# A change to a kernel

A Trainium2 kernel in raw Bass. Each change is traced through the code before it is run; then its result is given, and at the end why.

## The inputs

From the reference program:

~~~python
kernel_name = 'mk_macaron_d1_jaxref_r8_e05bc9'
~~~

The reference program's inputs, by name, type and shape:

~~~text
L0_attn_x: float32 [2, 1024, 128]
L0_attn_Wq: float32 [128, 1024]
L0_attn_Wk: float32 [128, 1024]
L0_attn_Wv: float32 [128, 1024]
L0_attn_W_pre_th: float32 [16, 16]
L0_attn_W_post_th: float32 [16, 16]
L0_attn_mem_k: float32 [16, 4, 64]
L0_attn_mem_v: float32 [16, 4, 64]
L0_attn_head_scale_params: float32 [1, 16, 1, 1]
L0_attn_Wg: float32 [128, 1024]
L0_attn_bg: float32 [1024]
L0_attn_Wo: float32 [1024, 128]
L0_ffn_w_gate: float32 [352, 128]
L0_ffn_w_up: float32 [352, 128]
L0_ffn_w_down: float32 [128, 352]
~~~

## The kernel

This version passes the check below. Parts that the changes do not touch are left out, as marked.

~~~python
from contextlib import ExitStack
import concourse.bass as bass
from concourse import mybir
ALU = mybir.AluOpType
ACT = mybir.ActivationFunctionType
F32 = mybir.dt.float32
BF16 = mybir.dt.bfloat16
U32 = mybir.dt.uint32
AX_X = mybir.AxisListType.X
P = 128
BANK = 512
NEG = -3.0e38
# ... lines 13 to 15 left out
TOPK = 64
QK_SCALE = 10.0
DIRECT_UNITS = 2
AIM = 55
# ... lines 20 to 25 stand in the diff
    return [(a, min(step, width - a)) for a in range(0, width, step)]
def chunks(width):
    return [(a, min(P, width - a)) for a in range(0, width, P)]
class Counter:
    def __init__(self, engine, sem):
        self.engine, self.sem, self.n = engine, sem, 0
    def mark(self, instruction):
        self.n += 1
        instruction.then_inc(self.sem, 1)
        return self.n
    def after(self, value):
        self.engine.wait_ge(self.sem, value)
    def link(self, instruction):
        self.after(self.mark(instruction))
def quantise_scale(link, v, src, amax, scale, rscale):
    link(v.tensor_reduce(amax, src, AX_X, ALU.max, apply_absolute_value=True))
# ... lines 42 to 45 left out
    link(v.scalar_tensor_tensor(out=level, in0=a, scalar=3.5, in1=level, op0=ALU.is_gt, op1=ALU.add))
    link(v.scalar_tensor_tensor(out=level, in0=a, scalar=2.5, in1=level, op0=ALU.is_gt, op1=ALU.add))
    link(v.tensor_scalar(tmp, a, 1.75, None, ALU.is_gt))
    for mid in (1.25, 0.75, 0.25):
        link(v.scalar_tensor_tensor(out=tmp, in0=a, scalar=mid, in1=tmp, op0=ALU.is_gt, op1=ALU.add))
    link(v.scalar_tensor_tensor(out=level, in0=tmp, scalar=0.5, in1=level, op0=ALU.mult, op1=ALU.add))
def macaron_kernel(nc, x, wq, wk, wv, wpreT, wpostT, mem_k, mem_v, head_scale, wg, bg, wo,
                   w_gate, w_up, w_down, z_table, step_table, out):
    B, N, D = x.shape
    H = wpreT.shape[0]
    HD = wq.shape[1]
    DH = HD // H
    MEM = mem_k.shape[0]
    I = w_gate.shape[0]
    NT = N // P
    PAIRS = H // 2
    J = N + MEM
    UNITS = N // 64
    G = 8
# ... lines 65 to 70 stand in the diff
    all_sems = []
    with ExitStack() as ctx:
        def sb(stack, name, shape, dt=F32):
            return stack.enter_context(nc.sbuf_tensor(name, shape, dt))
        def ps(stack, name, shape, dt=F32):
            return stack.enter_context(nc.psum_tensor(name, shape, dt))
        def sem(name):
            s = nc.alloc_semaphore(name)
            all_sems.append(s)
# ... lines 80 to 86 stand in the diff
        mix_pre = sb(ctx, "mix_pre", [P, P])
        mix_post = sb(ctx, "mix_post", [P, P])
        row_sel = sb(ctx, "row_sel", [G, P], BF16)
        row_mask = sb(ctx, "row_mask", [G, G, 64], BF16)
        x_sb = sb(ctx, "x_sb", [P, NT, D])
        setup_weights(nc, ctx, sb, ps, sem, ident, mix_pre, mix_post, row_sel, row_mask, wpreT, wpostT,
                      w_gate, w_up, w_down, w_gu_dram, w_dn_dram, I, ICH, BLK_X, BLK_H, G, H)
        first_loop_sem = len(all_sems)
        def layer_norm(v, link, rows, stats, mv, std, rstd, xn, var_ready, std_ready):
            for t in rows:
                ins = v.bn_stats(stats[:, t, :], x_sb[:, t, :])
            link(ins)
            for t in rows:
                ins = v.bn_aggr(mv[:, t, :], stats[:, t, :])
            link(ins)
            v.tensor_scalar(std[:, :], mv[:, :, 1], LN_EPS, None, ALU.add).then_inc(var_ready, 1)
            nc.vector.wait_ge(std_ready, 1)
            link(v.reciprocal(rstd[:, :], std[:, :]))
            for t in rows:
                ins = v.tensor_scalar(xn[:, t, :], x_sb[:, t, :], mv[:, t, 0:1], rstd[:, t:t + 1],
                                      ALU.subtract, ALU.mult)
            return ins
        def ffn(b, phase):
            first, final = phase == 0, phase == 1
            nm = f"f{phase}_"
            with ExitStack() as f:
                w_gu = sb(f, nm + "w_gu", [P, 2 * I])
                w_dn = sb(f, nm + "w_dn", [P, len(ICH), P])
                stats = sb(f, nm + "stats", [P, NT, 6])
                mv = sb(f, nm + "mv", [P, NT, 2])
# ... lines 117 to 174 left out
                def _(dve):
# ... lines 176 to 181 left out
                    def quantise(k, src, dst, n):
# ... lines 183 to 189 left out
                        v.tensor_tensor(xs[:, 0:n].rearrange("p (n e) -> p n e", e=QBLOCK), s3,
                                        rscale[:, 0:blocks].unsqueeze(2).to_broadcast([P, blocks, QBLOCK]),
                                        ALU.mult).then_inc(scaled, 1)
# ... lines 193 to 197 left out
                    for k in range(NT // HB):
                        for t in range(HB * k, HB * (k + 1)):
# ... lines 200 to 204 left out
                            ins.then_inc(hid_done, 1)
# ... lines 206 to 275 left out
                        def turn(t):
                            if t >= 2:
                                pe.wait_ge(hqT_ready, t - 1)
                            else:
                                pe.wait_ge(xqT_ready, 2)
                            for c, (a0, m) in enumerate(ICH):
                                o = (t % HB) * I + a0
                                ins = te.transpose(tp[0:m, t % 2, c * P:(c + 1) * P], hq[:, o:o + m], ident[:, :])
                            ins.then_inc(hT_ready, 1)
# ... lines 285 to 297 left out
        def project(b, kT, v_sb):
            with ExitStack() as f:
# ... lines 300 to 399 left out
                def _(act):
# ... lines 401 to 418 left out
                    for n, (kind, c, m) in enumerate(tiles):
                        act.wait_ge(proj_ready, n + 1)
                        if kind == "v":
                            a.activation(v_sb[0:m, c, :], proj[0:m, n % 2, :], ACT.Copy).then_inc(proj_read, 1)
# ... lines 423 to 438 left out
                def _(pe):
                    te = nc.tensor
                    pe.wait_ge(xn_ready, 1)
                    for t in range(NT):
                        ins = te.transpose(turned[:, t // 4, (t % 4) * P:(t % 4 + 1) * P], xn[:, t, :], ident[:, :])
                        if t % 4 == 3:
                            ins.then_inc(xnT_ready, 1)
# ... lines 446 to 456 left out
                    def turn(k):
                        kind, c, m = tiles[normed[k]]
                        pe.wait_ge(rows_ready, k + 1)
                        if k >= 2:
                            pe.wait_ge(turned_read, k - 1)
                        for p in range(PAIRS):
                            ins = te.transpose(turned[:, k % 2, p * P:p * P + m], rows_n[0:m, k % 2, p * P:(p + 1) * P],
                                               ident[0:m, 0:m])
                        ins.then_inc(turned_ready, 1)
                    for n, (kind, c, m) in enumerate(tiles):
# ... lines 467 to 481 left out
                        ins.then_inc(proj_ready, 1)
# ... lines 483 to 486 left out
        def attention(b, kT, v_sb):
            with ExitStack() as f:
                SLOTS = 5
# ... lines 490 to 496 left out
                mixed = sb(f, "a_mixed", [P, MIXED, J])
                probs = sb(f, "a_probs", [P, PROBS, J])
                above = sb(f, "a_above", [P, 2, J], BF16)
                unused = sb(f, "a_unused", [P, J], BF16)
                attnT = sb(f, "a_attnT", [P, AT_SLOTS, H, 64])
                top = sb(f, "a_top", [P, TOPK])
                top16 = sb(f, "a_top16", [P, 16])
# ... lines 504 to 508 left out
                stats = sb(f, "a_stats", [P, SMALL, 6])
                mv = sb(f, "a_mv", [P, SMALL, 2])
                sigma = sb(f, "a_sigma", [P, SMALL])
                negstep = sb(f, "a_negstep", [P, SMALL])
                t0 = sb(f, "a_t0", [P, SMALL])
                negt = sb(f, "a_negt", [P, 3, SMALL])
                negt_short = sb(f, "a_negt_short", [P, SMALL], BF16)
                base = sb(f, "a_base", [P, 2, SMALL])
# ... lines 517 to 523 left out
                rtotal = sb(f, "a_rtotal", [P, SMALL])
                post = sb(f, "a_post", [P, 2, P])
                qk_ps = ps(f, "a_qk_ps", [P, 2, BANK])
                mix_ps = ps(f, "a_mix_ps", [P, 2, BANK])
                at_ps = ps(f, "a_at_ps", [P, 2, BANK])
                pv_ps = ps(f, "a_pv_ps", [P, PAIRS, 64])
                o_ps = ps(f, "a_o_ps", [P, BANK])
# ... lines 531 to 537 stand in the diff
                qk_ready = sem("a_qk_ready")
                qk_staged = sem("a_qk_staged")
                written = [sem(f"a_written{k}") for k in range(2)]
                gathered = [sem(f"a_gathered{k}") for k in range(SLOTS)]
                mix_ready = sem("a_mix_ready")
                mix_copied = sem("a_mix_copied")
                max_ready = sem("a_max_ready")
                spread_ready = sem("a_spread_ready")
                threshold = [sem(f"a_threshold{k}") for k in range(3)]
                counted = [sem(f"a_counted{k}") for k in range(3)]
# ... lines 548 to 551 left out
                exp_ready = sem("a_exp_ready")
                probs_ready = sem("a_probs_ready")
                rtotal_ready = sem("a_rtotal_ready")
# ... lines 555 to 561 stand in the diff
                added = sem("a_added")
                width = [MEM + 64 * (u + 1) for u in range(UNITS)]
                npiece = [len(pieces(wd)) for wd in width]
                T = UNITS * G
                FIRST = DIRECT_UNITS * G
                def qk_count(u, p):
                    return sum(npiece[:u]) * PAIRS + npiece[u] * (p + 1)
                def mix_count(t):
                    return sum(npiece[:t // G]) * G + npiece[t // G] * (t % G + 1)
                slot0 = [sum(len(chunks(wd)) for wd in width[:u]) for u in range(UNITS)]
                def at_slot(u, c):
                    return (slot0[u] + c) % AT_SLOTS
                def banks(u):
                    cs = [(c, a0, m) for c, (a0, m) in enumerate(chunks(width[u]))]
                    return [cs[k:k + 4] for k in range(0, len(cs), 4)]
                def runs(u, bank):
                    out = []
                    for j, (c, a0, m) in enumerate(bank):
                        if out and m == P and at_slot(u, c) == at_slot(u, c - 1) + 1:
                            out[-1][1] += 1
                        else:
                            out.append([j, 1, at_slot(u, c), m])
                    return out
# ... lines 585 to 603 stand in the diff
                    u = (s - lag) // G - 1
                    return u if (s - lag) % G == G - 1 and 0 <= u < UNITS - 1 else None
                STEPS = END + 4
                block = f.enter_context(nc.Block())
                @block.sync
                def _(sp):
                    sp.dma_start(w_o[:, :, :], wo.rearrange("(a p) n -> p a n", p=P)).then_inc(consts_in, 16)
# ... lines 611 to 629 stand in the diff
                        if g == 0:
                            for k in range(2):
# ... lines 632 to 656 stand in the diff
                        if u is not None and u + 1 < UNITS:
                            load_gates(u + 1)
                @block.gpsimd
                def _(pool):
                    g = nc.gpsimd
                    steps = Counter(pool, pool_step)
                    steps.link(g.memset(q_diag[:, :, :], 0.0))
                    g.memset(ones[:, :], 1.0)
                    for r in range(16):
                        ins = g.memset(rank_iota[:, r:r + 1], float(r))
                    ins.then_inc(zeroed, 1)
                    pool.wait_ge(consts_in, 48)
                    def cell(x, t):
                        return x[:, t % SMALL:t % SMALL + 1]
                    def first_threshold(t):
                        pool.wait_ge(spread_ready, t - FIRST + 1)
                        steps.link(g.tensor_tensor(cell(negstep, t), cell(sigma, t), step_tab[:, t:t + 1], ALU.mult))
# ... lines 674 to 689 stand in the diff
                                                   cell(base[:, 1], t), ALU.mult, ALU.add))
                        g.tensor_copy(cell(negt[:, 2], t), cell(negt_short, t)).then_inc(threshold[2], 1)
                    def rank_below(t):
# ... lines 693 to 714 stand in the diff
                    steps = Counter(dve, dve_step)
# ... lines 716 to 721 stand in the diff
                    def eight_at_a_time(t, src, scratch, ordered):
                        for r in range(TOPK // 8):
                            eight = top[:, 8 * r:8 * r + 8]
                            ordered(v.max(eight, src))
                            if r < TOPK // 8 - 1:
                                ordered(v.match_replace(out=scratch, in_to_replace=eight, in_values=src, imm_value=GONE))
                            src = scratch
                        return v.tensor_copy(cell(kth, t), top[:, TOPK - 1:TOPK])
                    def again_if_missed(t):
                        wd = width[t // G]
                        dve.wait_ge(hits_copied, t - FIRST + 1)
                        rows_found = v.value_load(hits[0:1, t % SMALL:t % SMALL + 1], min_val=0, max_val=P)
                        with v.If(rows_found != P):
                            v.drain()
                            eight_at_a_time(t, mixed[:, t % MIXED, 0:wd], probs[:, (t + 1) % PROBS, 0:wd],
                                            lambda ins: v.drain())
                            v.drain()
                    def mask(t):
                        wd = width[t // G]
                        dve.wait_ge(kth_ready, t + 1)
                        dve.wait_ge(exp_ready, t + 1)
                        v.scalar_tensor_tensor(out=probs[:, t % PROBS, 0:wd], in0=mixed[:, t % MIXED, 0:wd],
                                               scalar=cell(kth, t), in1=probs[:, t % PROBS, 0:wd],
                                               op0=ALU.is_ge, op1=ALU.mult, accum_out=cell(total, t)).then_inc(probs_ready, 1)
# ... lines 746 to 753 stand in the diff
                            dve.wait_ge(mix_copied, mix_count(new))
# ... lines 755 to 795 stand in the diff
                            place_made = steps.mark(v.tensor_scalar(
# ... lines 797 to 803 stand in the diff
                                                   in1=top16[:, :], op0=ALU.mult, op1=ALU.mult,
# ... lines 805 to 816 stand in the diff
                        dve.wait_ge(o_ready, u + 1)
                        o = 64 * (u % 2)
                        rows = x_sb[o:o + 64, u // 2, :]
                        v.tensor_tensor(rows, o_ps[o:o + 64, 0:D], rows, ALU.add).then_inc(added, 1)
                    dve.wait_ge(zeroed, 1)
# ... lines 822 to 828 stand in the diff
                def _(act):
                    a = nc.scalar
# ... lines 831 to 848 stand in the diff
                            copied[0] += 1
                    def count(t, k):
                        wd = width[t // G]
                        act.wait_ge(threshold[k], t - FIRST + 1)
                        if k == 2 and t >= 2:
                            act.wait_ge(kth_ready, t - 1)
                        out = above[:, t % 2, 0:wd] if k == 2 else unused[:, 0:wd]
                        a.activation(out, mixed[:, t % MIXED, 0:wd], ACT.Sign, bias=cell(negt[:, k], t),
                                     scale=1.0 + 2.0 ** -23 if k == 2 else 1.0,
                                     accum_out=cell(signs[:, k], t)).then_inc(counted[k], 1)
                    def exponentials(t):
                        wd = width[t // G]
                        act.wait_ge(max_ready, t + 1)
                        act.wait_ge(kth_ready, t + 1)
                        if t >= 1:
                            act.wait_ge(probs_ready, t)
                        a.activation(probs[:, t % PROBS, 0:wd], mixed[:, t % MIXED, 0:wd], ACT.Exp,
                                     bias=cell(negmax, t)).then_inc(exp_ready, 1)
# ... lines 867 to 879 stand in the diff
                                    attnT[0:m, sl:sl + k, :, g:64:G],
                                    at_ps[0:m, turned[0] % 2, j * P:(j + k) * P].rearrange(
                                        "p (c h i) -> p c h i", c=k, h=H), ACT.Copy)
                            ins.then_inc(at_copied, 1)
# ... lines 884 to 928 stand in the diff
                            masked = lo < a0 + n
                            o = mix_ps[:, mixes[0] % 2, :]
                            ins = te.matmul(o[:, 0:n], mix_pre[:, :], regrouped[:, t % SLOTS, a0:a0 + n],
                                            start=True, stop=not masked)
                            if masked:
                                ins = te.matmul(o[:, lo - a0:n], row_sel[:, :], row_mask[:, g, lo - diag:a0 + n - diag],
                                                start=False, stop=True)
                            ins.then_inc(mix_ready, 1)
                            mixes[0] += 1
                    def sum_hits(t):
                        pe.wait_ge(kth_ready, t + 1)
                        if t > FIRST:
                            pe.wait_ge(hits_copied, t - FIRST)
                        if projected[0]:
# ... lines 943 to 952 stand in the diff
                                ins = te.matmul(at_ps[0:m, turned[0] % 2, j * P:(j + 1) * P],
# ... lines 954 to 974 stand in the diff
                            pe.wait_ge(hits_copied, min(s - 3, T - 1) - FIRST + 1)
                        projected[0] = u + 1
                        if u >= 1:
                            pe.wait_ge(added, u)
                        o = 64 * (u % 2)
                        for p in range(PAIRS):
                            ins = te.matmul(o_ps[o:o + 64, 0:D], gate_u[:, p, :], w_o[:, p, :],
                                            start=(p == 0), stop=(p == PAIRS - 1))
                        ins.then_inc(o_ready, 1)
                    pe.wait_ge(consts_in, 48)
# ... lines 985 to 1015 stand in the diff
                kT = sb(kv, "kT", [P, PAIRS, J])
                v_sb = sb(kv, "v_sb", [P, KC, HD])
                project(b, kT, v_sb)
                attention(b, kT, v_sb)
# ... lines 1020 to 1022 left out
def setup_weights(nc, ctx, sb, ps, sem, ident, mix_pre, mix_post, row_sel, row_mask, wpreT, wpostT,
                  w_gate, w_up, w_down, w_gu_dram, w_dn_dram, I, ICH, BLK_X, BLK_H, G, H):
    NCH = len(ICH)
    with ExitStack() as f:
# ... lines 1027 to 1047 left out
        turned = sem("s_turned")
# ... lines 1049 to 1052 left out
        def _(sp):
            sp.wait_ge(zeroed, 3)
            for k, src in enumerate((w_gate, w_up)):
                for c, (a0, m) in enumerate(ICH):
                    sp.dma_start(nat[0:m, NCH * k + c, :], src[a0:a0 + m, :]).then_inc(loaded, 16)
# ... lines 1058 to 1069 left out
        def _(pool):
# ... lines 1071 to 1079 left out
            g.affine_select(out=rs, in_=rs, compare_op=ALU.not_equal, fill=1.0, base=0,
                            pattern=[[0, H], [-1, G]], channel_multiplier=1).then_inc(consts, 1)
# ... lines 1082 to 1084 left out
        def _(dve):
# ... lines 1086 to 1089 left out
            v.memset(mix_post[:, :], 0.0).then_inc(zeroed, 1)
# ... lines 1091 to 1094 left out
            v.tensor_tensor(xs[:, :].rearrange("p (n e) -> p n e", e=QBLOCK), n3,
                            rscale[:, :].unsqueeze(2).to_broadcast([P, nb, QBLOCK]), ALU.mult).then_inc(scaled, 1)
# ... lines 1097 to 1101 left out
            v.tensor_tensor(wqz[:, :], level[:, :], sign[:, :], ALU.mult).then_inc(quantised, 1)
        @block.scalar
        def _(act):
# ... lines 1105 to 1109 left out
            for k in range(2):
                act.wait_ge(turned, k + 1)
                a.activation(wT[:, k, 0:I], tp[:, k, 0:I], ACT.Copy).then_inc(copied, 1)
            act.wait_ge(turned, 3)
# ... lines 1114 to 1117 left out
        def _(pe):
# ... lines 1119 to 1121 left out
            for k in range(2):
# ... lines 1123 to 1125 left out
                ins.then_inc(turned, 1)
# ... lines 1127 to 1129 left out
            ins.then_inc(turned, 1)
# ... lines 1131 to 1141 left out
    step = np.zeros((P, rows // groups), np.float32)
# ... lines 1143 to 1175 left out
~~~

## The check

Each version is built for the chip and then run in the instruction-level simulator with its race detector on. The run must end, and the outputs must be finite and agree with the reference within bounds. A version can fail by a data race, a semaphore race, a deadlock, NaN or inf, wrong values, a read of memory that it has not written, or a refusal by the build. The simulator fills memory that was never written with NaN and refuses most reads of bytes that still belong to an earlier tile.

## Change 1, to the kernel above

~~~diff
--- before.py
+++ after.py
@@ -20,6 +20,7 @@
 DAMPING = 0.7
 SAMPLE = 256
 QBLOCK = 16
+EVERY, HEAD, TAIL = slice(None), slice(None, 1), slice(1, None)
 def pieces(width):
     n = -(-width // BANK)
     step = -(-width // (4 * n)) * 4
@@ -65,6 +66,7 @@
     KC = len(chunks(J))
     BLK_X = D // QBLOCK
     BLK_H = I // QBLOCK
+    SCORE_SLOTS = 3
     HB = 4
     ICH = chunks(I)
     assert D == P and 2 * DH == P and H * G == P
@@ -80,7 +82,7 @@
             return s
         q_dram = nc.dram_tensor("q_scratch", (UNITS, P, PAIRS, 64), F32, kind="Internal").ap()
         gate_dram = nc.dram_tensor("gate_scratch", (P, PAIRS, N), F32, kind="Internal").ap()
-        s_dram = nc.dram_tensor("score_scratch", (2, PAIRS, P, N + MEM), F32, kind="Internal").ap()
+        s_dram = nc.dram_tensor("score_scratch", (SCORE_SLOTS, PAIRS, P, N + MEM), F32, kind="Internal").ap()
         w_gu_dram = nc.dram_tensor("w_gu_scratch", (P, 2 * I), F32, kind="Internal").ap()
         w_dn_dram = nc.dram_tensor("w_dn_scratch", (P, len(ICH), P), F32, kind="Internal").ap()
         ident = sb(ctx, "ident", [P, P])
@@ -531,7 +533,7 @@
                 hits_ps = o_ps[0:1, 2 * P:2 * P + 1]
                 consts_in = sem("a_consts_in")
                 zeroed = sem("a_zeroed")
-                q_in = sem("a_q_in")
+                q_in = [sem(f"a_q_in{k}") for k in range(2)]
                 gate_in = sem("a_gate_in")
                 dve_step = sem("a_dve_step")
                 pool_step = sem("a_pool_step")
@@ -555,7 +557,6 @@
                 post_ready = sem("a_post_ready")
                 at_ready = sem("a_at_ready")
                 at_copied = sem("a_at_copied")
-                at_done = sem("a_at_done")
                 pv_ready = sem("a_pv_ready")
                 gated = sem("a_gated")
                 o_ready = sem("a_o_ready")
@@ -585,19 +586,24 @@
                 nbank = [len(banks(u)) for u in range(UNITS)]
                 def at_count(t):
                     return sum(nbank[:t // G]) * G + nbank[t // G] * (t % G + 1)
-                def next_pairs(t):
-                    u, g = divmod(t, G)
-                    return (u + 1, range(2 * g, 2 * g + 2)) if g < 4 and u + 1 < UNITS else (u, ())
+                def pair_of(s):
+                    u, p = divmod(s + 4, G)
+                    return u + 1, p
                 END = T + 4
-                def crowded(u):
-                    return len(chunks(width[u])) + len(chunks(width[u - 1])) > AT_SLOTS
-                def value_pairs(s):
+                def value_chunks(s):
                     u, g = divmod(s, G)
                     if s >= T:
-                        return UNITS - 1, range(PAIRS) if s == END else ()
-                    if u >= 1 and crowded(u):
-                        return u - 1, range(PAIRS) if g == 4 else ()
-                    return u - 1, range(2 * (g - 4), 2 * (g - 4) + 2) if g >= 4 and u >= 1 else ()
+                        return UNITS - 1, (chunks_of(UNITS - 1) if s == END else ())
+                    if u == 0 or g < 4:
+                        return u - 1, ()
+                    n = len(chunks(width[u - 1]))
+                    first = max(-(-n // 4), n + len(chunks(width[u])) - AT_SLOTS)
+                    cuts = [0] + [first + (n - first) * k // 3 for k in range(4)]
+                    return u - 1, range(cuts[g - 4], cuts[g - 3])
+                def chunks_of(u):
+                    return range(len(chunks(width[u])))
+                def values_count(u):
+                    return slot0[u] + len(chunks(width[u]))
                 def after_values(s, lag):
                     if s == END + lag:
                         return UNITS - 1
@@ -611,19 +617,22 @@
                     sp.dma_start(z_tab[:, :], z_table).then_inc(consts_in, 16)
                     sp.dma_start(step_tab[:, :], step_table).then_inc(consts_in, 16)
                     sp.wait_ge(zeroed, 1)
-                    def load_queries(u):
+                    def load_queries(u, half):
+                        pairs = slice(4 * half, 4 * half + 4)
                         if u >= 1:
-                            sp.wait_ge(qk_ready, qk_count(u - 1, PAIRS - 1))
+                            sp.wait_ge(qk_ready, qk_count(u - 1, 4 * half + 3))
                         for k in range(2):
-                            sp.dma_start(q_diag[64 * k:64 * k + 64, :, 64 * k:64 * k + 64],
-                                         q_dram[u, 64 * k:64 * k + 64]).then_inc(q_in, 16)
+                            sp.dma_start(q_diag[64 * k:64 * k + 64, pairs, 64 * k:64 * k + 64],
+                                         q_dram[u, 64 * k:64 * k + 64, pairs]).then_inc(q_in[half], 16)
                     def load_gates(u):
                         if u >= 1:
                             sp.wait_ge(o_ready, u)
                         sp.dma_start(gate_u[:, :, :], gate_dram[:, :, 64 * u:64 * u + 64]).then_inc(gate_in, 16)
                     def write_scores(u, p):
+                        if p == 0 and u >= SCORE_SLOTS:
+                            sp.wait_ge(mix_ready, mix_count(G * (u - SCORE_SLOTS + 1) - 1))
                         sp.wait_ge(qk_staged, qk_count(u, p))
-                        sp.dma_start(s_dram[u % 2, p, :, 0:width[u]], stage[:, p % 2, 0:width[u]]).then_inc(
+                        sp.dma_start(s_dram[u % SCORE_SLOTS, p, :, 0:width[u]], stage[:, p % 2, 0:width[u]]).then_inc(
                             written[p % 2], 16)
                     def read_group(t):
                         u, g = divmod(t, G)
@@ -632,25 +641,26 @@
                                 sp.wait_ge(written[k], 64 * (u + 1))
                         if t >= SLOTS:
                             sp.wait_ge(mix_ready, mix_count(t - SLOTS))
-                        rows = s_dram[u % 2].rearrange("a (k g) j -> (a k) g j", g=G)
+                        rows = s_dram[u % SCORE_SLOTS].rearrange("a (k g) j -> (a k) g j", g=G)
                         sp.dma_start(regrouped[:, t % SLOTS, 0:width[u]], rows[:, g, 0:width[u]]).then_inc(
                             gathered[t % SLOTS], 16)
-                    load_queries(0)
+                    def after_pair(u, p):
+                        write_scores(u, p)
+                        if p % 4 == 3 and u + 1 < UNITS:
+                            load_queries(u + 1, p // 4)
+                    load_queries(0, 0)
+                    load_queries(0, 1)
                     load_gates(0)
                     for p in range(PAIRS):
-                        write_scores(0, p)
-                    load_queries(1)
+                        after_pair(0, p)
                     for t in range(SLOTS - 1):
                         read_group(t)
+                    for p in range(4):
+                        after_pair(1, p)
                     for s in range(STEPS):
-                        u, todo = next_pairs(s) if s < T else (0, ())
-                        if len(todo):
-                            if todo[0] == 0 and u >= 2:
-                                sp.wait_ge(mix_ready, mix_count(G * (u - 1) - 1))
-                            for p in todo:
-                                write_scores(u, p)
-                        if s % G == 4 and s // G + 2 < UNITS:
-                            load_queries(s // G + 2)
+                        u, p = pair_of(s)
+                        if u < UNITS:
+                            after_pair(u, p)
                         if s + SLOTS - 1 < T:
                             read_group(s + SLOTS - 1)
                         u = after_values(s, 2)
@@ -674,16 +684,14 @@
                         steps.link(g.tensor_scalar(cell(t0, t), cell(sigma, t), z_tab[:, t:t + 1],
                                                    mv[:, t % SMALL, 0:1], ALU.mult, ALU.add))
                         g.tensor_scalar(cell(negt[:, 0], t), cell(t0, t), -1.0, None, ALU.mult).then_inc(threshold[0], 1)
-                        pool.wait_ge(threshold[0], t - FIRST + 1)
-                        steps.link(g.tensor_scalar(cell(base[:, 0], t), cell(negstep, t), float(width[t // G] - 2 * AIM),
-                                                   cell(negt[:, 0], t), ALU.mult, ALU.add))
+                    def correction_base(t, k):
+                        pool.wait_ge(threshold[k], t - FIRST + 1)
+                        steps.link(g.tensor_scalar(cell(base[:, k], t), cell(negstep, t), float(width[t // G] - 2 * AIM),
+                                                   cell(negt[:, k], t), ALU.mult, ALU.add))
                     def second_threshold(t):
                         pool.wait_ge(counted[0], t - FIRST + 1)
                         g.tensor_scalar(cell(negt[:, 1], t), cell(signs[:, 0], t), cell(negstep, t),
                                         cell(base[:, 0], t), ALU.mult, ALU.add).then_inc(threshold[1], 1)
-                        pool.wait_ge(threshold[1], t - FIRST + 1)
-                        steps.link(g.tensor_scalar(cell(base[:, 1], t), cell(negstep, t), float(width[t // G] - 2 * AIM),
-                                                   cell(negt[:, 1], t), ALU.mult, ALU.add))
                     def third_threshold(t):
                         pool.wait_ge(counted[1], t - FIRST + 1)
                         steps.link(g.tensor_scalar(cell(negt_short, t), cell(signs[:, 1], t), cell(negstep, t),
@@ -693,22 +701,25 @@
                         pool.wait_ge(counted[2], t - FIRST + 1)
                         g.tensor_scalar(cell(rank, t), cell(signs[:, 2], t), -0.5, TOPK - 1 - 0.5 * width[t // G],
                                         ALU.mult, ALU.add).then_inc(rank_ready, 1)
-                    for s in range(T + 3):
+                    def scale_post(t):
+                        pool.wait_ge(rtotal_ready, t + 1)
+                        if t >= 2:
+                            pool.wait_ge(at_ready, at_count(t - 2))
+                        g.tensor_scalar(post[:, t % 2, :], mix_post[:, :], cell(rtotal, t), None,
+                                        ALU.mult).then_inc(post_ready, 1)
+                    for s in range(T + 4):
+                        if 0 <= s - 4:
+                            scale_post(s - 4)
                         if FIRST <= s - 1 < T:
+                            second_threshold(s - 1)
+                            correction_base(s - 1, 1)
                             third_threshold(s - 1)
                         if FIRST <= s < T:
                             first_threshold(s)
                         if FIRST <= s - 1 < T:
                             rank_below(s - 1)
                         if FIRST <= s < T:
-                            second_threshold(s)
-                        t = s - 3
-                        if t >= 0:
-                            pool.wait_ge(rtotal_ready, t + 1)
-                            if t >= 2:
-                                pool.wait_ge(at_done, t - 1)
-                            g.tensor_scalar(post[:, t % 2, :], mix_post[:, :], cell(rtotal, t), None,
-                                            ALU.mult).then_inc(post_ready, 1)
+                            correction_base(s, 0)
                 @block.vector
                 def _(dve):
                     v = nc.vector
@@ -716,6 +727,7 @@
                     def cell(x, t):
                         return x[:, t % SMALL:t % SMALL + 1]
                     def minus_maximum(t):
+                        dve.wait_ge(mix_copied, mix_count(t))
                         wd = width[t // G]
                         v.tensor_reduce(cell(negmax, t), mixed[:, t % MIXED, 0:wd], AX_X, ALU.max,
                                         negate=True).then_inc(max_ready, 1)
@@ -746,8 +758,24 @@
                     def invert_total(t):
                         dve.wait_ge(probs_ready, t + 1)
                         v.reciprocal(cell(rtotal, t), cell(total, t)).then_inc(rtotal_ready, 1)
-                    def step(new, kt, old):
+                    def step(s):
+                        new, kt, old = s, s - 2, s - 3
                         has_new, has_kt, has_old = FIRST <= new < T, FIRST <= kt < T, 0 <= old < T
+                        if has_kt:
+                            wd = width[kt // G]
+                            scratch = probs[:, kt % PROBS, 0:wd]
+                            dve.wait_ge(at_ready, at_count(kt - PROBS))
+                            dve.wait_ge(counted[2], kt - FIRST + 1)
+                            below_made = steps.mark(v.scalar_tensor_tensor(
+                                out=scratch, in0=above[:, kt % 2, 0:wd], scalar=NEG, in1=mixed[:, kt % MIXED, 0:wd],
+                                op0=ALU.mult, op1=ALU.min))
+                        if 0 <= s - 4 < T:
+                            invert_total(s - 4)
+                        if has_old:
+                            minus_maximum(old)
+                        if has_kt:
+                            steps.after(below_made)
+                            eight_made = steps.mark(v.max(top16[:, 0:8], scratch))
                         if has_new:
                             seen = width[new // G] - 64 - MEM
                             by = -(-seen // SAMPLE)
@@ -755,41 +783,23 @@
                             stats_made = steps.mark(v.bn_stats(stats[:, new % SMALL, :],
                                                                mixed[:, new % MIXED, MEM:MEM + seen:by]))
                         if has_kt:
-                            wd = width[kt // G]
-                            scratch = probs[:, kt % PROBS, 0:wd]
-                            dve.wait_ge(at_done, kt - PROBS + 1)
-                            dve.wait_ge(counted[2], kt - FIRST + 1)
-                            below_made = steps.mark(v.scalar_tensor_tensor(
-                                out=scratch, in0=above[:, kt % 2, 0:wd], scalar=NEG, in1=mixed[:, kt % MIXED, 0:wd],
-                                op0=ALU.mult, op1=ALU.min))
-                        if has_new:
-                            steps.after(stats_made)
-                            variance_made = steps.mark(v.bn_aggr(mv[:, new % SMALL, :], stats[:, new % SMALL, :]))
-                        if has_kt:
-                            steps.after(below_made)
-                            eight_made = steps.mark(v.max(top16[:, 0:8], scratch))
-                        if has_new:
-                            bits = cell(sigma, new).bitcast(U32)
-                            steps.after(variance_made)
-                            half_made = steps.mark(v.tensor_scalar(bits, mv[:, new % SMALL, 1:2].bitcast(U32), 1, None,
-                                                                   ALU.logical_shift_right))
-                        if has_kt:
                             steps.after(eight_made)
                             rest_made = steps.mark(v.match_replace(out=scratch, in_to_replace=top16[:, 0:8],
                                                                    in_values=scratch, imm_value=GONE))
                         if has_new:
-                            steps.after(half_made)
-                            v.tensor_scalar(bits, bits, float(0x1FBD1DF5), None, ALU.add).then_inc(spread_ready, 1)
-                        if 0 <= new < T:
-                            dve.wait_ge(mix_copied, mix_count(new))
-                            minus_maximum(new)
+                            steps.after(stats_made)
+                            steps.link(v.bn_aggr(mv[:, new % SMALL, :], stats[:, new % SMALL, :]))
+                            bits = cell(sigma, new).bitcast(U32)
+                            half_made = steps.mark(v.tensor_scalar(bits, mv[:, new % SMALL, 1:2].bitcast(U32), 1, None,
+                                                                   ALU.logical_shift_right))
                         if has_kt:
                             steps.after(rest_made)
                             sixteen_made = steps.mark(v.max(top16[:, 8:16], scratch))
-                        if has_old:
-                            if old >= FIRST:
-                                again_if_missed(old)
-                            mask(old)
+                        if old >= FIRST and has_old:
+                            again_if_missed(old)
+                        if has_new:
+                            steps.after(half_made)
+                            v.tensor_scalar(bits, bits, float(0x1FBD1DF5), None, ALU.add).then_inc(spread_ready, 1)
                         if has_kt:
                             steps.after(sixteen_made)
                             dve.wait_ge(rank_ready, kt - FIRST + 1)
@@ -797,7 +807,7 @@
                                 onehot[:, 0, :], rank_iota[:, :], cell(rank, kt), 0.0, ALU.is_equal, ALU.add,
                                 accum_out=cell(hit, kt)))
                         if has_old:
-                            invert_total(old)
+                            mask(old)
                         if has_kt:
                             steps.after(place_made)
                             v.scalar_tensor_tensor(out=onehot[:, 1, :], in0=onehot[:, 0, :], scalar=1.0,
@@ -805,12 +815,12 @@
                                                    accum_out=cell(kth, kt)).then_inc(kth_ready, 1)
                         elif 0 <= kt < FIRST:
                             if kt >= PROBS:
-                                dve.wait_ge(at_done, kt - PROBS + 1)
+                                dve.wait_ge(at_ready, at_count(kt - PROBS))
                             wd = width[kt // G]
                             eight_at_a_time(kt, mixed[:, kt % MIXED, 0:wd], probs[:, kt % PROBS, 0:wd],
                                             steps.link).then_inc(kth_ready, 1)
                     def gate(u):
-                        dve.wait_ge(pv_ready, PAIRS * (u + 1))
+                        dve.wait_ge(pv_ready, values_count(u))
                         dve.wait_ge(gate_in, 16 * (u + 1))
                         v.tensor_tensor(gate_u[:, :, :], pv_ps[:, :, :], gate_u[:, :, :], ALU.mult).then_inc(gated, 1)
                     def add(u):
@@ -822,7 +832,7 @@
                     for s in range(STEPS):
                         if after_values(s, 3) is not None:
                             add(after_values(s, 3))
-                        step(s, s - 2, s - 3)
+                        step(s)
                         if after_values(s, 1) is not None:
                             gate(after_values(s, 1))
                 @block.scalar
@@ -831,18 +841,18 @@
                     staged, copied, turned = [0], [0], [0]
                     def cell(x, t):
                         return x[:, t % SMALL:t % SMALL + 1]
-                    def stage_pair(u, p):
-                        if p >= 2 or u >= 1:
+                    def stage_pair(u, p, part=EVERY):
+                        if part.start is None and (p >= 2 or u >= 1):
                             act.wait_ge(written[p % 2], 16 * (4 * u + p // 2))
-                        for a0, n in pieces(width[u]):
+                        for a0, n in pieces(width[u])[part]:
                             act.wait_ge(qk_ready, staged[0] + 1)
                             a.activation(stage[:, p % 2, a0:a0 + n], qk_ps[:, staged[0] % 2, 0:n],
                                          ACT.Copy).then_inc(qk_staged, 1)
                             staged[0] += 1
-                    def copy_mixed(t):
-                        if t >= MIXED:
+                    def copy_mixed(t, part=EVERY):
+                        if part.start is None and t >= MIXED:
                             act.wait_ge(probs_ready, t - MIXED + 1)
-                        for a0, n in pieces(width[t // G]):
+                        for a0, n in pieces(width[t // G])[part]:
                             act.wait_ge(mix_ready, copied[0] + 1)
                             a.activation(mixed[:, t % MIXED, a0:a0 + n], mix_ps[:, copied[0] % 2, 0:n],
                                          ACT.Copy).then_inc(mix_copied, 1)
@@ -867,13 +877,12 @@
                     def copy_hits(t):
                         act.wait_ge(hits_ready, t - FIRST + 1)
                         a.activation(hits[0:1, t % SMALL:t % SMALL + 1], hits_ps, ACT.Copy).then_inc(hits_copied, 1)
-                    def copy_attnT(t):
+                    def copy_attnT(t, part):
                         u, g = divmod(t, G)
-                        if g == 0 and u >= 1:
-                            last = u - 1 if crowded(u) else u - 2
-                            if last >= 0:
-                                act.wait_ge(pv_ready, PAIRS * (last + 1))
-                        for bank in banks(u):
+                        for bank in banks(u)[part]:
+                            last = slot0[u] + bank[-1][0] - AT_SLOTS
+                            if g == 0 and last >= 0:
+                                act.wait_ge(pv_ready, last + 1)
                             act.wait_ge(at_ready, turned[0] + 1)
                             for j, k, sl, m in runs(u, bank):
                                 ins = a.activation(
@@ -884,45 +893,51 @@
                             turned[0] += 1
                     for p in range(PAIRS):
                         stage_pair(0, p)
+                    for p in range(4):
+                        stage_pair(1, p)
                     copy_mixed(0)
                     for s in range(STEPS):
-                        u, todo = next_pairs(s) if s < T else (0, ())
+                        u, p = pair_of(s)
+                        if FIRST <= s - 1 < T:
+                            count(s - 1, 0)
+                        if s + 1 < T:
+                            copy_mixed(s + 1, HEAD)
+                        if FIRST <= s - 3 < T:
+                            copy_hits(s - 3)
+                        if u < UNITS:
+                            stage_pair(u, p, HEAD)
+                        if FIRST <= s - 1 < T:
+                            count(s - 1, 1)
+                        if 0 <= s - 4 < T:
+                            copy_attnT(s - 4, HEAD)
                         if 0 <= s - 3 < T:
                             exponentials(s - 3)
                         if FIRST <= s - 1 < T:
-                            count(s - 1, 1)
+                            count(s - 1, 2)
+                        if s + 1 < T:
+                            copy_mixed(s + 1, TAIL)
                         if 0 <= s - 4 < T:
-                            copy_attnT(s - 4)
-                        if FIRST <= s - 3 < T:
-                            copy_hits(s - 3)
-                        for p in todo[:1]:
-                            stage_pair(u, p)
-                        if s + 1 < T:
-                            copy_mixed(s + 1)
-                        if FIRST <= s - 1 < T:
-                            count(s - 1, 2)
-                        if FIRST <= s < T:
-                            count(s, 0)
-                        for p in todo[1:]:
-                            stage_pair(u, p)
+                            copy_attnT(s - 4, TAIL)
+                        if u < UNITS:
+                            stage_pair(u, p, TAIL)
                 @block.tensor
                 def _(pe):
                     te = nc.tensor
                     made, mixes, turned, projected = [0], [0], [0], [0]
-                    def scores(u, p):
-                        if p == 0:
-                            pe.wait_ge(q_in, 32 * (u + 1))
-                        for a0, n in pieces(width[u]):
+                    def scores(u, p, part=EVERY):
+                        if p % 4 == 0:
+                            pe.wait_ge(q_in[p // 4], 32 * (u + 1))
+                        for a0, n in pieces(width[u])[part]:
                             if made[0] >= 2:
                                 pe.wait_ge(qk_staged, made[0] - 1)
                             te.matmul(qk_ps[:, made[0] % 2, 0:n], q_diag[:, p, :], kT[:, p, a0:a0 + n],
                                       start=True, stop=True).then_inc(qk_ready, 1)
                             made[0] += 1
-                    def mix(t):
+                    def mix(t, part=EVERY):
                         u, g = divmod(t, G)
                         pe.wait_ge(gathered[t % SLOTS], 16 * (t // SLOTS + 1))
                         diag = width[u] - 64
-                        for a0, n in pieces(width[u]):
+                        for a0, n in pieces(width[u])[part]:
                             if mixes[0] >= 2:
                                 pe.wait_ge(mix_copied, mixes[0] - 1)
                             lo = max(diag, a0)
@@ -943,10 +958,11 @@
                             pe.wait_ge(added, projected[0])
                         te.matmul(hits_ps, hit[:, t % SMALL:t % SMALL + 1], ones[:, :], start=True,
                                   stop=True).then_inc(hits_ready, 1)
-                    def turn(t):
-                        pe.wait_ge(probs_ready, t + 1)
-                        pe.wait_ge(post_ready, t + 1)
-                        for bank in banks(t // G):
+                    def turn(t, part):
+                        if part.start is None:
+                            pe.wait_ge(probs_ready, t + 1)
+                            pe.wait_ge(post_ready, t + 1)
+                        for bank in banks(t // G)[part]:
                             if turned[0] >= 2:
                                 pe.wait_ge(at_copied, turned[0] - 1)
                             for j, (c, a0, m) in enumerate(bank):
@@ -954,21 +970,20 @@
                                                 probs[:, t % PROBS, a0:a0 + m], post[:, t % 2, :], start=True, stop=True)
                             ins.then_inc(at_ready, 1)
                             turned[0] += 1
-                    def turn_done():
-                        pe.wait_ge(at_ready, turned[0])
-                        pe.sem_inc(at_done, 1)
-                    def values(u, p):
-                        if p == 0:
-                            pe.wait_ge(at_copied, at_count(G * u + G - 1))
-                            if u >= 1:
-                                pe.wait_ge(gated, u)
-                        cs = chunks(width[u])
-                        for k in range(2):
-                            h = 2 * p + k
-                            for c, (a0, m) in enumerate(cs):
-                                ins = te.matmul(pv_ps[64 * k:64 * k + 64, p, :], v_sb[0:m, c, h * DH:(h + 1) * DH],
-                                                attnT[0:m, at_slot(u, c), h, :], start=(c == 0), stop=(c == len(cs) - 1))
-                        ins.then_inc(pv_ready, 1)
+                    def values(u, cs):
+                        all_chunks = chunks(width[u])
+                        for c in cs:
+                            if c == 0:
+                                pe.wait_ge(at_copied, at_count(G * u + G - 1))
+                                if u >= 1:
+                                    pe.wait_ge(gated, u)
+                            m = all_chunks[c][1]
+                            for h in range(H):
+                                k = h % 2
+                                ins = te.matmul(pv_ps[64 * k:64 * k + 64, h // 2, :], v_sb[0:m, c, h * DH:(h + 1) * DH],
+                                                attnT[0:m, at_slot(u, c), h, :], start=(c == 0),
+                                                stop=(c == len(all_chunks) - 1))
+                            ins.then_inc(pv_ready, 1)
                     def project_out(u, s):
                         pe.wait_ge(gated, u + 1)
                         if FIRST <= s - 3:
@@ -985,31 +1000,32 @@
                     pe.wait_ge(zeroed, 1)
                     for p in range(PAIRS):
                         scores(0, p)
+                    for p in range(4):
+                        scores(1, p)
                     mix(0)
                     for s in range(STEPS):
-                        u, todo = value_pairs(s)
-                        early = s < T and len(todo) == PAIRS
-                        if early:
-                            for p in todo:
-                                values(u, p)
-                        if 0 <= s - 4 < T:
-                            turn(s - 4)
+                        u, p = pair_of(s)
+                        value_unit, cs = value_chunks(s)
                         if FIRST <= s - 3 < T:
                             sum_hits(s - 3)
-                        if 0 <= s - 4 < T:
-                            turn_done()
+                        if u < UNITS:
+                            scores(u, p, HEAD)
                         if s + 1 < T:
-                            mix(s + 1)
-                        if s < T:
-                            u, todo = next_pairs(s)
-                            for p in todo:
-                                scores(u, p)
-                        u, todo = value_pairs(s)
-                        if not early:
-                            for p in todo:
-                                values(u, p)
+                            mix(s + 1, HEAD)
                         if after_values(s, 2) is not None:
                             project_out(after_values(s, 2), s)
+                        if s % G == 4 and s < T:
+                            values(value_unit, cs)
+                        if 0 <= s - 4 < T:
+                            turn(s - 4, HEAD)
+                        if s + 1 < T:
+                            mix(s + 1, TAIL)
+                        if u < UNITS:
+                            scores(u, p, TAIL)
+                        if 0 <= s - 4 < T:
+                            turn(s - 4, TAIL)
+                        if not (s % G == 4 and s < T):
+                            values(value_unit, cs)
         with nc.Fori(0, B) as b:
             ffn(b, 0)
             with ExitStack() as kv:
~~~

### Trace

1. Hunks in order.
- Constants: EVERY/HEAD/TAIL slices and SCORE_SLOTS = 3. `s_dram` gets 3 slots.
- `q_in` becomes two semaphores. `at_done` is removed.
- `pair_of`, `value_chunks`, `chunks_of` and `values_count` replace the pair helpers. `pv_ready` now counts chunks.
- sync: `load_queries` works by halves, and score writes run four pairs earlier.
- gpsimd: `correction_base` is split off, `scale_post` moves to s-4 and waits on `at_ready`, and the thresholds are reordered.
- vector: `minus_maximum` carries its own `mix_copied` wait and is called for `old`. `step(s)` is reordered, and `at_done` waits become `at_ready`.
- scalar: copies are split HEAD/TAIL, and `count` moves to s-1.
- tensor: scores, mix and turn are split HEAD/TAIL. `values` loops chunks outside heads.

2. Do three score slots hold? `write_scores(3,0)` runs at s=12, since divmod(16,8) = (2,0) gives u=3. It waits `mix_count(7)`, and mix(7) is issued at s=6. That mix followed its `gathered` wait, so the DRAM reads of unit 0 have landed. Reader side: `read_group(8)` at s=4 waits `written[k]` ≥ 128, while pair (2,0) was issued just before it on the same semaphore. Could (2,0) supply the count? `stage_pair(2,0,HEAD)` waits `written[0]` ≥ 16*8 = 128 before staging, so (2,0) is only issued once (1,6) has landed. That closes it.

3. Query halves. `load_queries(u,half)` waits `qk_count(u-1, 4*half+3)`, after the last matmul reading those four pairs. Two DMAs share `q_in[half]`, and PE waits the full 32*(u+1). The next load is issued only after PE has passed that wait, so the count cannot be met by a later load.

4. `at_done` to `at_ready`. Turn increments on each bank's last matmul. `at_count(t-2)` in `scale_post` covers every bank of turn t-2, so `post[t%2]` is free. The Trainium skill says TensorE matmuls complete in program order and an increment on the matmul fires at completion, so this is a sound replacement.

5. attnT ring. At g=4, `first = max(ceil(n/4), n + n_u - AT_SLOTS)` chunks of the previous unit are consumed before `turn(s-4, HEAD)`. `copy_attnT` waits `pv_ready` ≥ slot0[u] + c - AT_SLOTS + 1, at most slot0[u-1] + first. PE emits those values before the turn of that step, so neither a cycle nor an overwrite appears.

6. Cycle check on a middle step. ACT `copy_mixed(s+1,HEAD)` waits `probs_ready` ≥ s+2-MIXED and now comes before `exponentials(s-3)`. Mask s-4 is the newest one available, so MIXED must be at least 5. MIXED's line is left out, so this stays open. The other links (`copy_hits` before `again_if_missed`, Pool second/third thresholds after `count(…,0)`) follow each other in order.

7. Who now orders DVE reads of `mixed`? Removed:
`if 0 <= new < T: dve.wait_ge(mix_copied, mix_count(new)); minus_maximum(new)`.
That ran for every s from 0, so DVE had waited for tile s before touching tile s-2. The new waits are `mix_count(t)` inside `minus_maximum(old)`, with old = s-3, and the one inside `if has_new`, which requires s ≥ FIRST = 16.

8. First trips by hand.
- s=0 and s=1: new < 16, kt = -2, -1 and old < 0, so `step` issues nothing.
- s=2: new=2 makes has_new false, kt=0 makes has_kt false, old=-1 makes has_old false. The `elif 0 <= kt < FIRST` branch runs. If kt < PROBS there is no wait at all, and `eight_at_a_time(0, mixed[:, 0, 0:wd], …)` issues `ordered(v.max(eight, src))` with src = mixed.

Before that the DVE queue holds only `dve.wait_ge(zeroed, 1)`, a Pool memset. The body of `eight_at_a_time` is printed in full; it links only `dve_step`.

9. Could another wait order it transitively? The writer is ACT `copy_mixed(0)`, incrementing `mix_copied`, after scores, DRAM writes, gathers and mix(0). Pool's `zeroed` follows none of those.
- s=3, kt=1: old=0 makes DVE wait for `mix_count(0)`, which covers tile 0 only; tile 1 is still unordered.
- - Middle trip s=9, kt=7: it waits `mix_count(6)`, which shows nothing about tile 7, and perhaps `at_count(7-PROBS)`.
- s=16, kt=14: has_new waits `mix_count(16)`, and from there it is covered.

So kt = 0..13 read `mixed[kt]` with no order against ACT's write. At s=2 the read plainly runs ahead of the write, on bytes this tensor never received. When ACT later writes `mixed[:,0]`, nothing orders it behind the DVE read. This is an unordered pair on SBUF.

10. `values`, chunk outer. 2*DH = 128 and H*8 = 128 give DH=64, H=16, PAIRS=8. `pv_ps` per partition is 8*64*4 = 2048 bytes, one bank. At c=0, heads 0, 2, …, 14 each issue `start=True` into partitions 0-63 at different columns. The Trainium skill's PSUM page says such a start clears the written bits of the whole 2 KiB bank on the quadrants written. After c=0 only head 14's columns (head 15's in the other half) keep their bits. At c=1, `start=False` overwrites heads 0..13, losing chunk 0's share. Earlier code finished one head's chain before starting the next. For any unit with two or more chunks this yields wrong, finite values in attention on the chip.

11. Remaining places. In `again_if_missed(old)` the scratch `probs[(old+1)%PROBS]` is kt's slot. It comes after the `sixteen_made` max is queued, with `v.drain()` first inside the If. `exponentials(s-3)` writes its slot after `kth_ready`, which follows the `at_ready` wait for that slot. `project_out` waits `hits_copied`, and `sum_hits` waits `added`, on the shared `o_ps` bank.

12. Two faults hold. The lost `mix_copied` wait is certain and met first, at DVE step 2 of the first pass. The cleared accumulation bits come later, at the first multi-chunk unit, and would give wrong values on the chip. The first could also surface as a read of unwritten bytes, since DVE runs ahead of ACT. The underlying defect is two accesses to `mixed` that nothing orders, so the forecast is a data race.

Verdict before the run: it fails with a data race (chance of passing: 3 in 100).

### Result

The version read memory that it had not written, or went out of bounds.

~~~text
RuntimeError: Attempt to read data for sbuf tensor a_mixed (id: 72) accessed memory that's potentially conflicting with
  - p_sq (line 76, 
~~~

## Trying a fix

Steps 8 and 9 found this: the refused read of `a_mixed`, whose bytes still count as `p_sq` (message cut there), is tile 0 at s=2. A repair must supply `mix_count(kt)` in the `FIRST` branch. Step 10's `start` slip is mended too.

~~~diff
--- before.py
+++ after.py
@@ -815,4 +815,5 @@
                                                    accum_out=cell(kth, kt)).then_inc(kth_ready, 1)
                         elif 0 <= kt < FIRST:
+                            dve.wait_ge(mix_copied, mix_count(kt))
                             if kt >= PROBS:
                                 dve.wait_ge(at_ready, at_count(kt - PROBS))
@@ -982,5 +983,5 @@
                                 k = h % 2
                                 ins = te.matmul(pv_ps[64 * k:64 * k + 64, h // 2, :], v_sb[0:m, c, h * DH:(h + 1) * DH],
-                                                attnT[0:m, at_slot(u, c), h, :], start=(c == 0),
+                                                attnT[0:m, at_slot(u, c), h, :], start=(c == 0 and h < 2),
                                                 stop=(c == len(all_chunks) - 1))
                             ins.then_inc(pv_ready, 1)
~~~

The new wait follows ACT's copy of tile kt, made at step kt-1, so it adds no cycle. Only heads 0 and 1 now clear the bank, one per 64-partition half; later heads overwrite at chunk 0 and add afterwards. The left-out `MIXED` and `PROBS` remain the risk: the new order needs `MIXED` of at least 5 and `PROBS` of at least 3, or it deadlocks. Both are likely met, so a pass is expected. Chance of passing: 82 in 100.

The patched version stopped with an error in the simulator.

~~~text
RuntimeError: I-17202: start=False matmul into a_pv_ps outside an open accumulation group in that PSUM bank (none started, already stopped, or the data belongs to another group): missing start=True?
~~~

### A second try, on top of the first

The unwritten read of `a_mixed` no longer stops the run, so that fault is likely gone, but the patch for `a_pv_ps` fell short. I-17202 refuses a `start=False` matmul outside an open group in that bank. With `h < 2`, only the columns of heads 0 and 1 were started at chunk 0; head 2 came next with `start=False` into columns that no matmul had started, and in a one-chunk unit head 0 had already stopped. The message does not say which case fired. A repair must keep one group open across all heads and chunks: one matmul of zeros with `start=True` over 128 partitions and 8*64 = 512 columns, adding matmuls with neither flag, and one zero matmul with `stop=True`. Column 0 of `rank_iota` holds the zeros. Per-head `start` would clear the bits again.

~~~diff
--- before.py
+++ after.py
@@ -972,4 +972,7 @@
                             ins.then_inc(at_ready, 1)
                             turned[0] += 1
+                    def add_zeros(start):
+                        return te.matmul(pv_ps[:, :, :].rearrange("p a i -> p (a i)"), ident[:, :],
+                                         rank_iota[:, 0:1].to_broadcast([P, PAIRS * 64]), start=start, stop=not start)
                     def values(u, cs):
                         all_chunks = chunks(width[u])
@@ -979,10 +982,12 @@
                                 if u >= 1:
                                     pe.wait_ge(gated, u)
+                                add_zeros(True)
                             m = all_chunks[c][1]
                             for h in range(H):
                                 k = h % 2
                                 ins = te.matmul(pv_ps[64 * k:64 * k + 64, h // 2, :], v_sb[0:m, c, h * DH:(h + 1) * DH],
-                                                attnT[0:m, at_slot(u, c), h, :], start=(c == 0 and h < 2),
-                                                stop=(c == len(all_chunks) - 1))
+                                                attnT[0:m, at_slot(u, c), h, :], start=False, stop=False)
+                            if c == len(all_chunks) - 1:
+                                ins = add_zeros(False)
                             ins.then_inc(pv_ready, 1)
                     def project_out(u, s):
~~~

The opening matmul fills the whole bank with zeros and sets its bits, so every head adds from chunk 0; the closing one carries the last `pv_ready` increment, which keeps the counts. It needs no new SBUF. New risks are the build refusing a step-0 moving operand or a `rank_iota` that is not fp32, and a group check stricter about partial outputs. `MIXED` and `PROBS` also remain unseen, so a pass is likelier than not. Chance of passing: 69 in 100.

The patched version passed the check.

The run confirms the two mends together; neither was tested alone, and the patched version was not run on a chip. The patch cures both faults and keeps the chunk order, but adds two full-bank matmuls of zeros per unit. The second try's "A repair must" asks too much. The first try's `start` flags already clear the bits only before any head has written, so by the rule for the written bits they mend the sums, and the matmuls of zeros answer only the simulator's refusal. Keeping those flags and moving `stop` to the last chunk's last two heads might answer it too. The first try's "A repair must supply `mix_count(kt)`" also asks too much: a wait for tile 0 at s=2 is enough. Both tries also rested on the left-out sizes `MIXED` and `PROBS`. The `rank_iota` operand's type rested on a left-out line.

## Why change 1 failed

The rule is the check's own: most reads of bytes that still belong to an earlier tile are refused. In the passing kernel, `step` ran `dve.wait_ge(mix_copied, mix_count(new))` on every trip with s < T, so at s=2 the Vector queue had waited for tile 2 before using tile 0. A chip would be harmed (not run): the Trainium skill's overview says engines synchronise only through semaphores, so `kth` would come from stale bytes.

For the second fault the Trainium skill's PSUM page gives the rule: a starting matmul clears the written bits of its bank on the quadrants it writes, and a later one without the flag overwrites where they are clear. Finishing one head's chain before the next had protected `pv_ps`.

The refusal after the first try is a rule of the simulator about open groups. That patch left `stop` on each head's last chunk, so head 0 closed its group before head 2's last matmul. Whether that or head 2's columns, which no `start` had covered, raised the message is not shown. By the same page `last_mm` has no observable effect on hardware.

The trace in hindsight. Steps 7 and 8 reached the cause, step 9 counted too many unordered tiles, and step 12 named the wrong kind of failure. It said the fault "could also surface as a read of unwritten bytes", yet forecast a data race.

Step 9 had already written "on bytes this tensor never received". The check lists such a read as its own failure. `project(b, kT, v_sb)` followed by `attention(b, kT, v_sb)`, each under its own `ExitStack`, shows that the space had just been given back. With a single early wait on Vector against a DRAM round trip, the read is likely to come first, so the refusal precedes any pairing with the later write.

Step 9's count is too high: only `kt` = 0 is unprotected. From s=3 on, `mask(old)` runs in the same step before the `elif` and waits `exp_ready` for tile s-3, and Scalar's in-order queue holds `copy_mixed(s-2)` ahead of `exponentials(s-3)`. Step 9 looked at `mix_count` and `at_count` and missed this wait, so its trips s=3 and s=9 are in fact ordered.

Step 10's second fault stands by the PSUM page, though no run showed the wrong values. Step 6 left `MIXED` open; the pass of the patched version shows that the left-out size is large enough.

To carry over. When a wait moves from an every-step place into a conditional or later call, list each reader on that engine that relied on it and walk the first trips. If the unordered read precedes the tile's first write in reused space, forecast the refused read rather than a race. When accumulation chains that share a PSUM bank and quadrant are interleaved, clear the written bits only before any of them has written there. The flags can also fail the simulator's rule on open groups, so look at `stop` as well as `start`.
